# A change to a kernel

A Trainium2 kernel in raw Bass. Each change is traced through the code before it is run; then its result is given, and at the end why.

## The inputs

From the reference program:

~~~python
kernel_name = 'mk_flamingo_gated_d1_seqx_r4_9ecc74'
~~~

The reference program's inputs, by name, type and shape:

~~~text
x: float32 [16, 128, 512]
ctx_2048: float32 [16, 128, 512]
g_xattn: float32 [1]
g_ffn: float32 [1]
L0_xattn_Wq: float32 [128, 128]
L0_xattn_bq: float32 [128]
L0_xattn_Wk: float32 [128, 128]
L0_xattn_bk: float32 [128]
L0_xattn_Wv: float32 [128, 128]
L0_xattn_bv: float32 [128]
L0_xattn_Wo: float32 [128, 128]
L0_xattn_bo: float32 [128]
L0_ffn_gate_up_packed: int32 [2816, 64]
L0_ffn_gate_up_scales: float16 [4, 2816]
L0_ffn_down_packed: int32 [512, 176]
L0_ffn_down_scales: float16 [11, 512]
~~~

## The kernel

This version passes the check below. Parts that the changes do not touch are left out, as marked.

~~~python
from contextlib import ExitStack
import numpy as np
import concourse.bass as bass
from concourse import mybir
ALU = mybir.AluOpType
ACT = mybir.ActivationFunctionType
AXIS_X = mybir.AxisListType.X
F32 = mybir.dt.float32
F32R = mybir.dt.float32r
BF16 = mybir.dt.bfloat16
F16 = mybir.dt.float16
FP8E3 = mybir.dt.float8e3
U32 = mybir.dt.uint32
P = 128
B = 16
T = 512
HEADS = 8
KC = P // HEADS
ROT = KC // 2
KT = T // P
INNER = 1408
IT = INNER // P
GU = 2 * INNER // P
LN_EPS = 1e-5
RMS_EPS = 1e-6
SCORE_SCALE = KC ** -0.5
STACK = 64
MAX_ROWS = 2
DATA_ROWS = 3 * KC
QUAD = 4
QUADS = HEADS // QUAD
PAIRS = HEADS // 2
GROUP = 4
GU_COLS = 2 * INNER
GU_WORDS, DN_WORDS = KT * GU_COLS // 4, IT * T // 4
BIT_STEPS = 3
DN_AT, GU_AT = 2, 3
X_GAIN = 2.0 ** 11
SLOTS = 2 * QUADS * KT
SPANS = QUADS * KT
ST_BANKS, S_BANKS = 3, 2
X_TILES, C_TILES, PROBS = 8, 4, 3
MIX_AT, ROT_AT, PASS_AT, V_AT = 3, 2, 5, 11
AHEAD_PROJ = 3
IMG_ROWS, K_ROW0 = 102, 49
STEP_ROWS = 6
def score_of(slot):
    return slot // KT, slot % KT
def weight_of(slot):
    span, jj = divmod(slot, 2)
    quad, kt = divmod(span, KT)
    return span, quad, kt, jj
# ... lines 53 to 71 left out
def score_items():
    return [("score", b, slot) for b in range(B) for slot in range(SLOTS)]
ST_NO = {item: n for n, item in enumerate(transposed_items())}
S_NO = {item: n for n, item in enumerate(score_items())}
def attend(nc, d, keep):
    with ExitStack() as ctx:
        sb = lambda name, shape, dt: ctx.enter_context(nc.sbuf_tensor(name, shape, dt))
        ps = lambda name, shape, dt: ctx.enter_context(nc.psum_tensor(name, shape, dt))
        sem = lambda name: ctx.enter_context(nc.semaphore(name))
        two = range(2)
# ... lines 82 to 84 left out
        bias = sb("qk_bias", [P, 2], F32)
        scale = sb("qk_scale", [P, 1], F32)
        bias_v = sb("bias_v", [P, 1], F32)
        ones_row = sb("ones_row", [1, P], F32)
        cos, sin = sb("cos", [P, T], F32), sb("sin", [P, T], F32)
        bias_o, gate_bias = sb("bias_o", [P, 1], F32), sb("gate_bias", [P, 1], F32)
        gate_in = sb("gate_in", [1, 2], F32)
        xt = [sb(f"xt{n}", [P, T], F32) for n in range(X_TILES - 2)] + keep["x_last"]
        ct = [sb(f"ct{n}", [P, T], F32) for n in range(C_TILES)]
        xn = sb("xn", [P, T], F32)
        stats, moments, rstd = sb("stats", [P, 6], F32), sb("moments", [P, 2], F32), sb("rstd", [P, 1], F32)
        variance, power = sb("variance", [P, 1], F32), keep["power"]
        neg_mean = sb("neg_mean", [P, 1], F32)
        proj = sb("proj", [P, 2, T], F32)
        swap, turned = sb("swap", [P, T], F32), sb("turned", [P, T], F32)
        split_head = sb("split_head", [P, 2, T], F32R)
        split_rest = sb("split_rest", [P, 2, T], F32R)
        qk_stack = [sb(f"qk_stack{p}", [P, 2, PAIRS, T], F32R) for p in two]
# ... lines 103 to 117 left out
        st_ps = [ps(f"st_ps{r}", [P, T], F32) for r in range(ST_BANKS)]
# ... lines 119 to 147 left out
        st_full = sem("st_full")
        st_read = sem("st_read")
        s_full = sem("s_full")
        s_read = sem("s_read")
        swapped = sem("swapped")
        cosine = sem("cosine")
        sine = sem("sine")
        rotated = sem("rotated")
        pass_head = sem("pass_head")
        pass_rest = sem("pass_rest")
        rot_head = sem("rot_head")
        rot_rest = sem("rot_rest")
        stored = [sem(f"stored_{w}") for w in ("rot", "pass")]
        half_in = [[sem(f"half_in{p}{h}") for h in two] for p in two]
        max_head = [sem(f"max_head{h}") for h in two]
        max_rest = [sem(f"max_rest{h}") for h in two]
# ... lines 164 to 176 left out
        WEIGHTS, TABLES = 16 * 3, 16 * 2
        PARTS = 16 * 4
        HALF = 16 * 2
        turn = lambda n: n // 2 + 1
# ... lines 181 to 183 left out
        with nc.Block() as block:
            def load_inputs(sp, n):
                if n >= X_TILES:
                    sp.wait_ge(x_stored[n % 2], turn(n - X_TILES) * 16)
                sp.dma_start(xt[n % X_TILES][:], d["x"][n]).then_inc(x_in[n % X_TILES], 16)
                if n >= C_TILES:
                    sp.wait_ge(st_full, ST_NO["v", n - C_TILES] + 1)
                sp.dma_start(ct[n % C_TILES][:], d["ctx"][n]).then_inc(c_in[n % C_TILES], 16)
            def swap_partners(sp, n):
                sp.wait_ge(st_read, ST_NO["rot", n] + 1)
                if n:
                    sp.wait_ge(rot_rest, n)
                for at in range(0, P, 64):
                    for to, source in ((at, at + 32), (at + 32, at)):
                        sp.dma_start(swap[to:to + 32, :], proj[source:source + 32, 0, :]).then_inc(swapped, 16)
            def store_head(sp, n, w):
                sp.wait_ge((rot_head, pass_head)[w], n + 1)
                rows = lambda first, count: image[n, first:first + STEP_ROWS * count:STEP_ROWS].rearrange("r h t -> r (h t)")
                tile = split_head[:, w, :].bitcast(F32)
                sp.dma_start(rows(3 * w + 1, 16), tile).then_inc(stored[w], 16)
                sp.dma_start(rows(3 * w, 8), tile[halves[0]]).then_inc(stored[w], 16)
                sp.dma_start(rows(K_ROW0 + 3 * w + 2, 8), tile[halves[1]]).then_inc(stored[w], 16)
            def store_rest(sp, n, w):
                sp.wait_ge((rot_rest, pass_rest)[w], n + 1)
                rows = image[n, 3 * w + 2:3 * w + 2 + STEP_ROWS * 16:STEP_ROWS].rearrange("r h t -> r (h t)")
                sp.dma_start(rows, split_rest[:, w, :].bitcast(F32)).then_inc(stored[w], 16)
            def load_half(sp, n, h):
                p = n % 2
                for w in two:
                    sp.wait_ge(stored[w], PARTS * (n + 1))
                if n >= 2:
                    sp.wait_ge(st_full, last_weight(n - 2, h))
                for odd in two:
                    rows = qk_stack[p][STACK * odd:STACK * odd + DATA_ROWS, :, columns(h), :].bitcast(F32)
                    heads = slice(odd * PAIRS + 2 * h, odd * PAIRS + 2 * h + 2)
                    both = image[n, 0:2 * K_ROW0, heads, :].rearrange("(s r) j t -> r s (j t)", s=2)[0:DATA_ROWS]
                    sp.dma_start(rows.rearrange("r s j t -> r s (j t)"), both).then_inc(half_in[p][h], 16)
            def store_max(sp, n, h):
                sp.wait_ge(max_line[h], n + 1)
                out = max_dram[n, h].rearrange("r o i (b e) -> b (r o i) e", e=32)
                sp.dma_start(out, max_lines[h][:].bitcast(F32)).then_inc(max_out[h], 16)
            def load_max(sp, n, h):
                sp.wait_ge(max_out[h], 16 * (n + 1))
                for odd in two:
                    row = STACK * odd + DATA_ROWS
                    sp.dma_start(q_stack[n % 2][row:row + MAX_ROWS, columns(h), :].bitcast(F32).rearrange("r j t -> r (j t)"),
                                 max_dram[n, h, :, odd].rearrange("r i e -> r (i e)")).then_inc(max_in[n % 2][h], 16)
            def gather_sums(sp, b, h):
                sp.wait_ge(pv_out[h], b + 1)
                if b:
                    sp.wait_ge(inverse_out, 16 * QUADS * b)
                first = KC if h == 0 else 0
                sp.dma_start(sums[64 * h:64 * h + 64, :], pv_sb[h][b % 2][first:P:2 * KC, :]).then_inc(sums_in[h], 16)
            def merge_quads(sp, b):
                sp.wait_ge(sums_in[0], 16 * (b + 1))
                for j in range(QUAD):
                    rows = slice(2 * KC * j + KC, 2 * KC * (j + 1))
                    sp.dma_start(pv_sb[0][b % 2][rows, :], pv_sb[1][b % 2][rows, :]).then_inc(merged[b % 2], 16)
            def store_inverse(sp, b):
                sp.wait_ge(inverses, b + 1)
                for h in two:
                    sp.dma_start(inv_dram[b, :, h, :], sums[64 * h:64 * h + 64, :]).then_inc(inverse_out, 16)
            def load_inverse(sp, b):
                sp.wait_ge(inverse_out, 16 * QUADS * (b + 1))
                if b:
                    sp.wait_ge(heads_ok, b)
                sp.dma_start(scale_of[:], inv_dram[b].rearrange("j h t -> (j h) t").unsqueeze(1).to_broadcast(
                    [HEADS, KC, T])).then_inc(inverse_in, 16)
            def store_x(sp, b):
                sp.wait_ge(x_ok, b + 1)
                if b >= 2:
                    sp.wait_ge(x_stored[b % 2], turn(b - 2) * 16)
                sp.dma_start(keep["x_dram"][b], xt[b % X_TILES][:]).then_inc(x_stored[b % 2], 16)
            def load_down_scale(sp, t):
                if t >= 2:
                    sp.wait_ge(dn_product, t - 1)
                sp.dma_start(dn_sc16[t % 2][:], d["down_scales"][t].rearrange("(a h) -> a h", a=1).to_broadcast([P, T])).then_inc(dn_sc_in[t % 2], 16)
            def sync_step(sp, b):
                nxt, proj_n = b + 1 < B, b + AHEAD_PROJ
                store_max(sp, b, 1)
                if nxt:
                    load_half(sp, b + 1, 1)
                load_max(sp, b, 1)
                if proj_n < B:
                    swap_partners(sp, proj_n)
                if b:
                    gather_sums(sp, b - 1, 1)
                    merge_quads(sp, b - 1)
                if b >= 2:
                    store_x(sp, b - 2)
                if b:
                    store_inverse(sp, b - 1)
                if nxt:
                    store_max(sp, b + 1, 0)
                if proj_n < B:
                    store_head(sp, proj_n, 1)
                if nxt:
                    load_max(sp, b + 1, 0)
                if b + 2 < B:
                    load_half(sp, b + 2, 0)
                if b:
                    load_inverse(sp, b - 1)
                if proj_n < B:
                    store_rest(sp, proj_n, 1)
                if b + 5 < B:
                    load_inputs(sp, b + 5)
                gather_sums(sp, b, 0)
                if proj_n < B:
                    store_head(sp, proj_n, 0)
                    store_rest(sp, proj_n, 0)
                if b < 2:
                    load_down(sp, b)
                if 1 <= b <= IT:
                    load_down_scale(sp, b - 1)
                if GU_AT <= b < GU_AT + 2:
                    load_gate_up(sp, b - GU_AT)
            def load_down(sp, half):
                rows = d["down_packed"].rearrange("(t c) w -> c t w", t=IT)
                words = dn_bits[halves[half], :].rearrange("c (t w) -> c t w", t=IT)
                sp.dma_start(words, rows).then_inc(dn_in, 16)
            def load_gate_up(sp, half):
                rows = d["gate_up_packed"].rearrange("(k c) w -> c k w", k=KT)
                words = gu_bits[halves[half], :].rearrange("c (k w) -> c k w", k=KT)
                sp.dma_start(words, rows).then_inc(gu_in, 16)
            @block.sync
            def _(sp):
                load_inputs(sp, 0)
                for out, name in ((wq, "wqT"), (wk, "wkT"), (bias, "qk_bias")):
                    sp.dma_start(out[:], d[name]).then_inc(weights_in, 16)
                for out, name in ((cos, "cos"), (sin, "sin")):
                    sp.dma_start(out[:], d[name]).then_inc(table_in, 16)
                load_inputs(sp, 1)
                load_inputs(sp, 2)
                load_inputs(sp, 3)
                swap_partners(sp, 0)
                for w in (1, 0):
                    store_head(sp, 0, w)
                    store_rest(sp, 0, w)
                sp.wait_ge(ones_set, 2)
                load_half(sp, 0, 0)
                swap_partners(sp, 1)
                load_half(sp, 0, 1)
                for w in (1, 0):
                    store_head(sp, 1, w)
                    store_rest(sp, 1, w)
                swap_partners(sp, 2)
                store_max(sp, 0, 0)
                load_half(sp, 1, 0)
                load_max(sp, 0, 0)
                for w in (1, 0):
                    store_head(sp, 2, w)
                    store_rest(sp, 2, w)
                load_inputs(sp, 4)
                for b in range(B):
                    sync_step(sp, b)
                gather_sums(sp, B - 1, 1)
                merge_quads(sp, B - 1)
                store_x(sp, B - 2)
                store_inverse(sp, B - 1)
                load_inverse(sp, B - 1)
                store_x(sp, B - 1)
# ... lines 345 to 393 left out
            def values(pe, b, span, part):
                quad, kt = divmod(span, KT)
                at = b * SPANS + span
                cols = halves_t[part]
                pe.wait_ge(st_read, ST_NO["weight", b, 4 * span + 3] + 1)
                if kt == 0 and part == 0:
                    if quad == 0:
                        pe.wait_ge(st_read, ST_NO["v", b] + 1)
                        if b == 0:
                            pe.wait_ge(consts, 6)
                        if b:
                            pe.wait_ge(pv_out[1], b)
                    else:
                        pe.wait_ge(pv_out[0], b + 1)
                for j in range(QUAD):
                    last = nc.tensor.matmul(pv_ps[2 * KC * j:2 * KC * (j + 1), cols], v_ones[b % 2][:, kt, j, quad, :],
                                            probs[at % PROBS][:, j, cols], start=(kt == 0 and part == 0), stop=(kt == KT - 1 and part == 1))
                if part == 1:
                    last.then_inc(pv_done, 1)
            def mix(pe, b):
                out = st_bank(pe, ("mix", b))
                pe.wait_ge(heads_ok, b + 1)
                nc.tensor.matmul(out[:], wo[:], heads_out[:], start=True, stop=True).then_inc(st_full, 1)
# ... lines 417 to 436 left out
            def _(pe):
                pe.wait_ge(weights_in, WEIGHTS)
                project_rot(pe, 0)
                project_pass(pe, 0)
                project_rot(pe, 1)
                project_pass(pe, 1)
                pe.wait_ge(wv_in, 16)
                project_v(pe, 0)
                project_rot(pe, 2)
                project_pass(pe, 2)
                pe.wait_ge(wo_in, 16 * 4)
                pe.wait_ge(gates_in, 32)
                pe.wait_ge(consts, 5)
                nc.tensor.matmul(pv_ps[:, 0:1], wo[:], bias_v[:], start=True, stop=True).then_inc(spread, 1)
                nc.tensor.matmul(pv_ps[:, 2:4], ones_row[:], gate_in[:], start=True, stop=True).then_inc(spread, 1)
                for slot in range(SLOTS):
                    score(pe, 0, slot)
                for b in range(B):
                    tensor_step(pe, b)
                values(pe, B - 1, SPANS - 2, 1)
                for part in two:
                    values(pe, B - 1, SPANS - 1, part)
                mix(pe, B - 2)
                mix(pe, B - 1)
            def bias_rot(act, n):
                item = ST_NO["rot", n]
                act.wait_ge(st_full, item + 1)
                if n:
                    act.wait_ge(cosine, n)
                    act.wait_ge(swapped, 64 * n)
                nc.scalar.activation(proj[:, 0], st_ps[item % ST_BANKS][:], ACT.Identity, bias=bias[:, 0:1],
                                     scale=scale[:]).then_inc(st_read, 1)
            def bias_pass(act, n):
                item = ST_NO["pass", n]
                act.wait_ge(st_full, item + 1)
                if n:
                    act.wait_ge(pass_rest, n)
                nc.scalar.activation(proj[:, 1], st_ps[item % ST_BANKS][:], ACT.Identity, bias=bias[:, 1:2],
                                     scale=scale[:]).then_inc(st_read, 1)
            def exponential(act, b, tile):
                item = ST_NO["weight", b, tile]
                span, odd = tile // 4, tile % 2
                at = b * SPANS + span
                act.wait_ge(st_full, item + 1)
                if tile % 4 == 0 and at >= PROBS:
                    act.wait_ge(pv_done, at - PROBS + 1)
                nc.scalar.activation(probs[at % PROBS][:, tile % 4, :], st_ps[item % ST_BANKS][:], ACT.Exp).then_inc(st_read, 1)
            def values_out(act, b, h):
                act.wait_ge(pv_done, b * SPANS + (h + 1) * KT)
                if b >= 2:
                    act.wait_ge(heads_ok, b - 1)
                nc.scalar.activation(pv_sb[h][b % 2][:], pv_ps[:], ACT.Copy).then_inc(pv_out[h], 1)
            def take_v(act, n):
                item = ST_NO["v", n]
                act.wait_ge(st_full, item + 1)
                if n == 0:
                    act.wait_ge(ones_set, 4)
                if n >= 2:
                    act.wait_ge(pv_done, (n - 1) * SPANS)
                out = v_ones[n % 2][:].rearrange("p k j q (a c) -> p (k j) (q a) c", a=2)[:, :, 0:4:3, :]
                nc.scalar.activation(out, st_ps[item % ST_BANKS][:].rearrange("p (x q c) -> p x q c", q=QUADS, c=KC), ACT.Copy).then_inc(st_read, 1)
            def gate(act, b):
                item = ST_NO["mix", b]
                act.wait_ge(st_full, item + 1)
                if b:
                    act.wait_ge(x_ok, b)
                else:
                    act.wait_ge(consts, 6)
                nc.scalar.activation(attn[:], st_ps[item % ST_BANKS][:], ACT.Identity, bias=gate_bias[:],
                                     scale=keep["gates"][:, 0:1]).then_inc(st_read, 1)
            def scalar_step(act, b):
                for slot in range(SLOTS):
# ... lines 509 to 516 left out
                    if slot == MIX_AT and b >= 2:
                        gate(act, b - 2)
                    if slot == ROT_AT and b + AHEAD_PROJ < B:
                        bias_rot(act, b + AHEAD_PROJ)
                    if slot == PASS_AT and b + AHEAD_PROJ < B:
                        bias_pass(act, b + AHEAD_PROJ)
            @block.scalar
            def _(act):
                nc.scalar.preload_act_table_set("exp_and_others")
                act.dma_start(wv[:], d["wvT"]).then_inc(wv_in, 16)
                for n, name in enumerate(("g_xattn", "g_ffn")):
                    act.dma_start(gate_in[:, n:n + 1], d[name].rearrange("(a n) -> a n", a=1)).then_inc(gates_in, 16)
                act.wait_ge(consts, 4)
                for n in range(AHEAD_PROJ):
                    if n == 2:
                        take_v(act, 0)
                    bias_rot(act, n)
                    bias_pass(act, n)
                    if n == 0:
                        for out, name in ((wo, "woT"), (keep["ident"], "ident")):
                            act.dma_start(out[:], d[name]).then_inc(wo_in, 16)
                        for out, name in ((bias_v, "bv"), (bias_o, "bo")):
                            act.dma_start(out[:], d[name].rearrange("(p a) -> p a", a=1)).then_inc(wo_in, 16)
                        act.dma_start(gu_sc16[:], d["gate_up_scales"]).then_inc(scales_in, 16)
                act.wait_ge(spread, 2)
                nc.scalar.activation(keep["gates"][:], pv_ps[:, 2:4], ACT.Tanh).then_inc(gated, 1)
                for b in range(B):
                    scalar_step(act, b)
                values_out(act, B - 1, 1)
                for b in (B - 2, B - 1):
                    gate(act, b)
            def rotate_own(engine, ops, n):
                engine.wait_ge(st_read, ST_NO["rot", n] + 1)
                if n:
                    engine.wait_ge(rotated, n)
                ops.tensor_tensor(turned[:], proj[:, 0], cos[:], ALU.mult).then_inc(cosine, 1)
            def rotate_partner(engine, ops, n):
                engine.wait_ge(swapped, 64 * (n + 1))
                ops.tensor_tensor(swap[:], swap[:], sin[:], ALU.mult).then_inc(sine, 1)
                engine.wait_ge(cosine, n + 1)
                engine.wait_ge(sine, n + 1)
                ops.tensor_tensor(swap[:], swap[:], turned[:], ALU.add).then_inc(rotated, 1)
            def rest_rot(engine, ops, n):
                engine.wait_ge(rot_head, n + 1)
                if n:
                    engine.wait_ge(stored[0], PARTS * n)
                ops.tensor_tensor(split_rest[:, 0], swap[:], split_head[:, 0].bitcast(F32), ALU.subtract).then_inc(rot_rest, 1)
            def rest_pass(engine, ops, n):
                engine.wait_ge(pass_head, n + 1)
                if n:
                    engine.wait_ge(stored[1], PARTS * n)
                ops.tensor_tensor(split_rest[:, 1], proj[:, 1], split_head[:, 1].bitcast(F32), ALU.subtract).then_inc(pass_rest, 1)
            def inverse_dev(pool, n):
                pool.wait_ge(stat, n * 2 + 2)
                if n:
                    pool.wait_ge(normed, n)
                nc.gpsimd.tensor_scalar(variance[:], moments[:, 1:2], LN_EPS, None, ALU.add).then_inc(guarded, 1)
                pool.wait_ge(guarded, n + 1)
                if n == 0:
                    pool.wait_ge(power_set, 1)
                nc.gpsimd.tensor_tensor(rstd[:], variance[:], power[:, 0:1], ALU.pow).then_inc(dev, 1)
            def normalise(engine, ops, n):
                engine.wait_ge(dev, n + 1)
                engine.wait_ge(negated, n + 1)
                if n:
                    engine.wait_ge(st_full, ST_NO["pass", n - 1] + 1)
                ops.tensor_scalar(xn[:], xt[n % X_TILES][:], neg_mean[:], rstd[:], ALU.add, ALU.mult).then_inc(normed, 1)
# ... lines 584 to 589 left out
            def residual(engine, ops, b):
                engine.wait_ge(st_read, ST_NO["mix", b] + 1)
                x = xt[b % X_TILES]
                ops.tensor_tensor(x[:], x[:], attn[:], ALU.add).then_inc(x_ok, 1)
            def statistics(dve, n):
                dve.wait_ge(x_in[n % X_TILES], 16 * (n // X_TILES + 1))
                if n:
                    dve.wait_ge(normed, n)
                nc.vector.bn_stats(stats[:], xt[n % X_TILES][:]).then_inc(stat, 1)
                dve.wait_ge(stat, n * 2 + 1)
                nc.vector.bn_aggr(moments[:], stats[:]).then_inc(stat, 1)
                dve.wait_ge(stat, n * 2 + 2)
                nc.vector.tensor_scalar(neg_mean[:], moments[:, 0:1], -1.0, None, ALU.mult).then_inc(negated, 1)
            def head_rot(engine, ops, n):
                engine.wait_ge(rotated, n + 1)
                if n:
                    engine.wait_ge(stored[0], PARTS * n)
                ops.tensor_copy(split_head[:, 0], swap[:]).then_inc(rot_head, 1)
            def head_pass(engine, ops, n):
                engine.wait_ge(st_read, ST_NO["pass", n] + 1)
                if n:
                    engine.wait_ge(stored[1], PARTS * n)
                ops.tensor_copy(split_head[:, 1], proj[:, 1]).then_inc(pass_head, 1)
            def maxima(dve, n, slot):
                item = S_NO["score", n, slot]
                j, qt = score_of(slot)
                dve.wait_ge(s_full, item + 1)
                out = max_rows[j // 2][:, 0].bitcast(F32).rearrange("p (o j k) -> p o j k", o=2, j=2)[:, :, j % 2, qt]
                nc.vector.tensor_reduce(out, s_ps[item % S_BANKS][:], AXIS_X, ALU.max).then_inc(s_read, 1)
            def turn_max(dve, n, h):
                dve.wait_ge(s_read, S_NO["score", n, (h + 1) * SLOTS // QUADS - 1] + 1)
# ... lines 621 to 670 left out
            def _(dve):
                nc.vector.memset(scale[halves[0], :], SCORE_SCALE).then_inc(consts, 1)
                nc.vector.memset(scale[halves[1], :], 1.0).then_inc(consts, 1)
                statistics(dve, 0)
                dve.wait_ge(weights_in, WEIGHTS)
                dve.wait_ge(consts, 2)
                for column in two:
                    nc.vector.tensor_scalar(bias[:, column:column + 1], bias[:, column:column + 1], scale[:], None,
                                            ALU.mult).then_inc(consts, 1)
                normalise(dve, nc.vector, 0)
                nc.vector.memset(ones_row[:], 1.0).then_inc(consts, 1)
                statistics(dve, 1)
                dve.wait_ge(table_in, TABLES)
                rotate_own(dve, nc.vector, 0)
                head_pass(dve, nc.vector, 0)
                normalise(dve, nc.vector, 1)
                rest_pass(dve, nc.vector, 0)
                statistics(dve, 2)
                rotate_partner(dve, nc.vector, 0)
                head_rot(dve, nc.vector, 0)
                rest_rot(dve, nc.vector, 0)
                rotate_own(dve, nc.vector, 1)
                head_pass(dve, nc.vector, 1)
                rest_pass(dve, nc.vector, 1)
                normalise(dve, nc.vector, 2)
                for slot in range(SLOTS):
                    maxima(dve, 0, slot)
                    if slot == 1:
                        statistics(dve, 3)
                    if slot == 7:
                        turn_max(dve, 0, 0)
                dve.wait_ge(gated, 1)
                nc.vector.scalar_tensor_tensor(gate_bias[:], pv_ps[:, 0:1], bias_o[:], keep["gates"][:, 0:1], ALU.add,
                                               ALU.mult).then_inc(consts, 1)
                dve.wait_ge(scales_in, 16)
                nc.vector.tensor_scalar(keep["gu_sc"][:, :, 0:IT], gu_sc16[:, :, 0:IT], 4.0 / X_GAIN, None, ALU.mult).then_inc(scales_ok, 1)
                nc.vector.tensor_scalar(keep["gu_sc"][:, :, IT:GU], gu_sc16[:, :, IT:GU], 16.0 / X_GAIN, None, ALU.mult).then_inc(scales_ok, 1)
                for b in range(B):
                    vector_step(dve, b)
                invert_sums(dve, B - 1)
                scale_heads(dve, nc.vector, B - 1)
                residual(dve, nc.vector, B - 1)
            def pool_step(pool, b):
                proj_n = b + AHEAD_PROJ
                if b >= 2:
                    residual(pool, nc.gpsimd, b - 2)
                if proj_n < B:
                    rotate_own(pool, nc.gpsimd, proj_n)
                    rotate_partner(pool, nc.gpsimd, proj_n)
                    head_rot(pool, nc.gpsimd, proj_n)
                    rest_rot(pool, nc.gpsimd, proj_n)
                    head_pass(pool, nc.gpsimd, proj_n)
                    rest_pass(pool, nc.gpsimd, proj_n)
                if b + 4 < B:
                    inverse_dev(pool, b + 4)
                    normalise(pool, nc.gpsimd, b + 4)
# ... lines 727 to 743 left out
            def _(pool):
                nc.gpsimd.memset(power[:], -0.5).then_inc(power_set, 1)
                for tile in k_stack:
                    nc.gpsimd.memset(tile.bitcast(F32), 1.0).then_inc(ones_set, 1)
                inverse_dev(pool, 0)
                for tile in v_ones:
                    nc.gpsimd.memset(tile[:], 1.0).then_inc(ones_set, 1)
                for n in (1, 2):
                    inverse_dev(pool, n)
                pool.wait_ge(table_in, TABLES)
                rotate_partner(pool, nc.gpsimd, 1)
                head_rot(pool, nc.gpsimd, 1)
                rest_rot(pool, nc.gpsimd, 1)
                rotate_own(pool, nc.gpsimd, 2)
                head_pass(pool, nc.gpsimd, 2)
                rest_pass(pool, nc.gpsimd, 2)
                rotate_partner(pool, nc.gpsimd, 2)
                head_rot(pool, nc.gpsimd, 2)
                rest_rot(pool, nc.gpsimd, 2)
                inverse_dev(pool, 3)
                normalise(pool, nc.gpsimd, 3)
                for b in range(B):
                    pool_step(pool, b)
                residual(pool, nc.gpsimd, B - 2)
BANKS = 4
NT = (B // GROUP) * IT
LAG = 2
H_RING = 3
STATS_AT, EVAC_AT, SQUARE_AT, ROOT_AT, NORM_AT, OUT_AT, TURN_AT = 1, 2, 3, 5, 6, 6, 9
def feed_forward(nc, d, keep):
    with ExitStack() as ctx:
        sb = lambda name, shape, dt: ctx.enter_context(nc.sbuf_tensor(name, shape, dt))
        ps = lambda name, shape, dt: ctx.enter_context(nc.psum_tensor(name, shape, dt))
        sem = lambda name: ctx.enter_context(nc.semaphore(name))
        two = range(2)
# ... lines 779 to 804 left out
        turned = sem("turned3")
# ... lines 806 to 826 left out
        stored = [sem(f"stored3{p}") for p in two]
# ... lines 828 to 831 left out
            def _(sp):
                def load(g):
                    sp.dma_start(xg[g % 3][:], keep["x_dram"][g * GROUP:(g + 1) * GROUP].rearrange("j p t -> p j t")).then_inc(xg_in[g % 3], 16)
                def store(g):
                    for j in range(GROUP):
                        sp.wait_ge(y_ok, g * GROUP + j + 1)
                        sp.dma_start(d["out"][g * GROUP + j], y_out[g % 2][:, j]).then_inc(stored[g % 2], 16)
                load(0)
                for stored_p in keep["x_stored"]:
                    sp.wait_ge(stored_p, 16 * (B // 2))
                load(1)
                load(2)
                store(0)
                load(3)
                for g in range(1, groups):
                    store(g)
                for p in two:
                    sp.wait_ge(stored[p], 16 * B // 2)
# ... lines 850 to 869 left out
            def statistics(dve, g, j):
                if j == 0:
                    dve.wait_ge(xg_in[g % 3], 16 * (g // 3 + 1))
                nc.vector.bn_stats(stats[:, j, :], xg[g % 3][:, j, :]).then_inc(stat, 1)
                dve.wait_ge(stat, 2 * (g * GROUP + j) + 1)
                if g:
                    dve.wait_ge(normed, g * GROUP)
                nc.vector.bn_aggr(moments[:, j, :], stats[:, j, :]).then_inc(stat, 1)
# ... lines 878 to 889 left out
            def normalise(engine, ops, g, j):
                engine.wait_ge(inv, g + 1)
                if g:
                    engine.wait_ge(turned, g * KT)
                ops.tensor_scalar(xn[:, j, :], xg[g % 3][:, j, :], moments[:, j, 0:1], rstd[:, 1, j:j + 1],
                                  ALU.subtract, ALU.mult).then_inc(normed, 1)
            def input_rest(dve, g, k):
                dve.wait_ge(x_heads, g * KT + k + 1)
                nc.vector.tensor_tensor(x_rest[g % 2][:, k], gu_ps[k][:], x_head[g % 2][:, k], ALU.subtract).then_inc(x_rests, 1)
# ... lines 899 to 945 left out
            def _(dve):
                for j in range(GROUP):
                    statistics(dve, 0, j)
                for j in range(GROUP):
                    normalise(dve, nc.vector, 0, j)
                for k in range(KT):
                    input_rest(dve, 0, k)
                for T_ in range(NT + 1):
                    vector_step(dve, T_)
                gain(dve, groups - 1)
                for j in range(GROUP):
                    finish(dve, groups - 1, j, y_ps)
# ... lines 958 to 976 left out
            def _(pool):
                invert_dev(pool, 0)
                for T_ in range(NT):
                    pool_step(pool, T_)
                root(pool, groups - 1)
# ... lines 982 to 1037 left out
            def _(act):
                nc.scalar.preload_act_table_set("silu_and_others")
                for k in range(KT):
                    input_head(act, 0, k)
                for T_ in range(NT + 1):
                    scalar_step(act, T_)
                for j in range(GROUP):
                    wait_y(act, groups - 1, j)
                    square(act, groups - 1, j, y_ps)
# ... lines 1047 to 1088 left out
            def _(pe):
                for k in range(KT):
                    turn_inputs(pe, 0, k)
                for T_ in range(NT + LAG):
                    g, t = divmod(T_, IT)
                    if T_ < NT:
                        for n in range(2 * KT):
                            gate_up(pe, T_, n)
                    if g + 1 < groups and t == TURN_AT:
                        for k in range(KT):
                            turn_inputs(pe, g + 1, k)
                    if T_ >= LAG:
                        project_down(pe, T_ - LAG)
def build(nc, d):
    with ExitStack() as ctx:
        sb = lambda name, shape, dt: ctx.enter_context(nc.sbuf_tensor(name, shape, dt))
        keep = {
# ... lines 1106 to 1110 left out
            "x_stored": [ctx.enter_context(nc.semaphore(f"x_stored{p}")) for p in range(2)],
# ... lines 1112 to 1114 left out
            "image": nc.dram_tensor("image", [B, IMG_ROWS, HEADS, T], F32).ap(),
            "max_dram": nc.dram_tensor("max_scratch", [B, QUADS, MAX_ROWS, 2, 2 * KT, P], F32).ap(),
            "inv_dram": nc.dram_tensor("inverse_scratch", [B, QUAD, QUADS, T], F32).ap(),
            "x_dram": nc.dram_tensor("x_scratch", [B, P, T], F32).ap(),
# ... lines 1119 to 1121 left out
def kernel(**inputs):
    import concourse.bacc as bacc
    from concourse.bass_utils import run_bass_kernel_spmd
    a = {k: np.ascontiguousarray(v) for k, v in inputs.items()}
    theta = (1.0 / np.float32(10000.0) ** (np.arange(0, ROT, 2, dtype=np.float32) / np.float32(ROT))).astype(np.float32)
    angle = np.arange(T, dtype=np.float32)[None, :] * np.concatenate([theta, theta])[:, None]
    turn = np.concatenate([-np.ones(ROT // 2, np.float32), np.ones(ROT // 2, np.float32)])[:, None]
    cos, sin = np.cos(angle), np.sin(angle) * turn
    order = np.array([[(2 * j + odd) * KC + w * ROT + c for c in range(ROT) for odd in range(2) for j in range(PAIRS)]
                      for w in range(2)]).reshape(P)
    bq, bk = (a[n][order].reshape(2, P // 2) for n in ("L0_xattn_bq", "L0_xattn_bk"))
    lanes = np.arange(P).reshape(QUADS, QUAD, KC).transpose(1, 0, 2).reshape(P)
# ... lines 1134 to 1138 left out
    by_row = lambda table: np.concatenate([np.repeat(t, HEADS, axis=0) for t in (table[:, place], table)]).astype(np.float32)
    arrays = {
# ... lines 1141 to 1144 left out
        "gate_up_packed": by_input(a["L0_ffn_gate_up_packed"][rows]),
        "gate_up_scales": np.ascontiguousarray(a["L0_ffn_gate_up_scales"][:, rows].reshape(KT, GU, P).transpose(2, 0, 1)),
        "down_packed": by_input(a["L0_ffn_down_packed"][place]), "down_scales": np.ascontiguousarray(a["L0_ffn_down_scales"][:, place]),
        "cos": by_row(cos), "sin": by_row(sin),
        "ident": np.eye(P, dtype=np.float32),
    }
    nc = bacc.Bacc("TRN2", target_bir_lowering=False, num_devices=1)
    d = {name: nc.dram_tensor(name + "_dram", v.shape, mybir.dt.from_np(v.dtype), kind="ExternalInput").ap()
         for name, v in arrays.items()}
    d["out"] = nc.dram_tensor("out_dram", (B, P, T), F32, kind="ExternalOutput").ap()
# ... lines 1155 to 1158 left out
~~~

## The check

Each version is built for the chip and then run in the instruction-level simulator with its race detector on. The run must end, and the outputs must be finite and agree with the reference within bounds. A version can fail by a data race, a semaphore race, a deadlock, NaN or inf, wrong values, a read of memory that it has not written, or a refusal by the build. The simulator fills memory that was never written with NaN and refuses most reads of bytes that still belong to an earlier tile.

## Change 1, to the kernel above

~~~diff
--- before.py
+++ after.py
@@ -86,7 +86,7 @@
         scale = sb("qk_scale", [P, 1], F32)
         bias_v = sb("bias_v", [P, 1], F32)
         ones_row = sb("ones_row", [1, P], F32)
-        cos, sin = sb("cos", [P, T], F32), sb("sin", [P, T], F32)
+        cos, sin = sb("cos", [P, T], F32), sb("sin", [P, 2, T], F32)
         bias_o, gate_bias = sb("bias_o", [P, 1], F32), sb("gate_bias", [P, 1], F32)
         gate_in = sb("gate_in", [1, 2], F32)
         xt = [sb(f"xt{n}", [P, T], F32) for n in range(X_TILES - 2)] + keep["x_last"]
@@ -95,8 +95,8 @@
         stats, moments, rstd = sb("stats", [P, 6], F32), sb("moments", [P, 2], F32), sb("rstd", [P, 1], F32)
         variance, power = sb("variance", [P, 1], F32), keep["power"]
         neg_mean = sb("neg_mean", [P, 1], F32)
-        proj = sb("proj", [P, 2, T], F32)
-        swap, turned = sb("swap", [P, T], F32), sb("turned", [P, T], F32)
+        proj = [sb(f"proj{p}", [P, 2, T], F32) for p in two]
+        cross = sb("cross", [P, 2, T], F32)
         split_head = sb("split_head", [P, 2, T], F32R)
         split_rest = sb("split_rest", [P, 2, T], F32R)
         qk_stack = [sb(f"qk_stack{p}", [P, 2, PAIRS, T], F32R) for p in two]
@@ -149,15 +149,12 @@
         st_read = sem("st_read")
         s_full = sem("s_full")
         s_read = sem("s_read")
-        swapped = sem("swapped")
+        crossed = sem("crossed")
         cosine = sem("cosine")
-        sine = sem("sine")
-        rotated = sem("rotated")
-        pass_head = sem("pass_head")
-        pass_rest = sem("pass_rest")
-        rot_head = sem("rot_head")
-        rot_rest = sem("rot_rest")
-        stored = [sem(f"stored_{w}") for w in ("rot", "pass")]
+        rotated = [sem(f"rotated{w}") for w in two]
+        heads = [sem(f"head{w}") for w in two]
+        rests = [sem(f"rest{w}") for w in two]
+        stored = [sem(f"stored{w}") for w in two]
         half_in = [[sem(f"half_in{p}{h}") for h in two] for p in two]
         max_head = [sem(f"max_head{h}") for h in two]
         max_rest = [sem(f"max_rest{h}") for h in two]
@@ -189,22 +186,15 @@
                 if n >= C_TILES:
                     sp.wait_ge(st_full, ST_NO["v", n - C_TILES] + 1)
                 sp.dma_start(ct[n % C_TILES][:], d["ctx"][n]).then_inc(c_in[n % C_TILES], 16)
-            def swap_partners(sp, n):
-                sp.wait_ge(st_read, ST_NO["rot", n] + 1)
-                if n:
-                    sp.wait_ge(rot_rest, n)
-                for at in range(0, P, 64):
-                    for to, source in ((at, at + 32), (at + 32, at)):
-                        sp.dma_start(swap[to:to + 32, :], proj[source:source + 32, 0, :]).then_inc(swapped, 16)
             def store_head(sp, n, w):
-                sp.wait_ge((rot_head, pass_head)[w], n + 1)
+                sp.wait_ge(heads[w], n + 1)
                 rows = lambda first, count: image[n, first:first + STEP_ROWS * count:STEP_ROWS].rearrange("r h t -> r (h t)")
                 tile = split_head[:, w, :].bitcast(F32)
                 sp.dma_start(rows(3 * w + 1, 16), tile).then_inc(stored[w], 16)
                 sp.dma_start(rows(3 * w, 8), tile[halves[0]]).then_inc(stored[w], 16)
                 sp.dma_start(rows(K_ROW0 + 3 * w + 2, 8), tile[halves[1]]).then_inc(stored[w], 16)
             def store_rest(sp, n, w):
-                sp.wait_ge((rot_rest, pass_rest)[w], n + 1)
+                sp.wait_ge(rests[w], n + 1)
                 rows = image[n, 3 * w + 2:3 * w + 2 + STEP_ROWS * 16:STEP_ROWS].rearrange("r h t -> r (h t)")
                 sp.dma_start(rows, split_rest[:, w, :].bitcast(F32)).then_inc(stored[w], 16)
             def load_half(sp, n, h):
@@ -258,45 +248,41 @@
                 if t >= 2:
                     sp.wait_ge(dn_product, t - 1)
                 sp.dma_start(dn_sc16[t % 2][:], d["down_scales"][t].rearrange("(a h) -> a h", a=1).to_broadcast([P, T])).then_inc(dn_sc_in[t % 2], 16)
+            def store_projections(sp, n):
+                for w in two:
+                    store_head(sp, n, w)
+                    store_rest(sp, n, w)
             def sync_step(sp, b):
                 nxt, proj_n = b + 1 < B, b + AHEAD_PROJ
-                store_max(sp, b, 1)
                 if nxt:
                     load_half(sp, b + 1, 1)
+                store_max(sp, b, 1)
+                if b + 5 < B:
+                    load_inputs(sp, b + 5)
                 load_max(sp, b, 1)
-                if proj_n < B:
-                    swap_partners(sp, proj_n)
                 if b:
                     gather_sums(sp, b - 1, 1)
                     merge_quads(sp, b - 1)
-                if b >= 2:
-                    store_x(sp, b - 2)
-                if b:
                     store_inverse(sp, b - 1)
                 if nxt:
                     store_max(sp, b + 1, 0)
-                if proj_n < B:
-                    store_head(sp, proj_n, 1)
+                if b + 2 < B:
+                    load_half(sp, b + 2, 0)
                 if nxt:
                     load_max(sp, b + 1, 0)
-                if b + 2 < B:
-                    load_half(sp, b + 2, 0)
                 if b:
                     load_inverse(sp, b - 1)
-                if proj_n < B:
-                    store_rest(sp, proj_n, 1)
-                if b + 5 < B:
-                    load_inputs(sp, b + 5)
-                gather_sums(sp, b, 0)
-                if proj_n < B:
-                    store_head(sp, proj_n, 0)
-                    store_rest(sp, proj_n, 0)
+                if b >= 2:
+                    store_x(sp, b - 2)
                 if b < 2:
                     load_down(sp, b)
                 if 1 <= b <= IT:
                     load_down_scale(sp, b - 1)
                 if GU_AT <= b < GU_AT + 2:
                     load_gate_up(sp, b - GU_AT)
+                gather_sums(sp, b, 0)
+                if proj_n < B:
+                    store_projections(sp, proj_n)
             def load_down(sp, half):
                 rows = d["down_packed"].rearrange("(t c) w -> c t w", t=IT)
                 words = dn_bits[halves[half], :].rearrange("c (t w) -> c t w", t=IT)
@@ -315,24 +301,15 @@
                 load_inputs(sp, 1)
                 load_inputs(sp, 2)
                 load_inputs(sp, 3)
-                swap_partners(sp, 0)
-                for w in (1, 0):
-                    store_head(sp, 0, w)
-                    store_rest(sp, 0, w)
+                store_projections(sp, 0)
                 sp.wait_ge(ones_set, 2)
-                load_half(sp, 0, 0)
-                swap_partners(sp, 1)
-                load_half(sp, 0, 1)
-                for w in (1, 0):
-                    store_head(sp, 1, w)
-                    store_rest(sp, 1, w)
-                swap_partners(sp, 2)
+                for h in two:
+                    load_half(sp, 0, h)
+                store_projections(sp, 1)
                 store_max(sp, 0, 0)
                 load_half(sp, 1, 0)
                 load_max(sp, 0, 0)
-                for w in (1, 0):
-                    store_head(sp, 2, w)
-                    store_rest(sp, 2, w)
+                store_projections(sp, 2)
                 load_inputs(sp, 4)
                 for b in range(B):
                     sync_step(sp, b)
@@ -458,20 +435,12 @@
                     values(pe, B - 1, SPANS - 1, part)
                 mix(pe, B - 2)
                 mix(pe, B - 1)
-            def bias_rot(act, n):
-                item = ST_NO["rot", n]
+            def bias_half(act, n, w):
+                item = ST_NO[("rot", "pass")[w], n]
                 act.wait_ge(st_full, item + 1)
-                if n:
-                    act.wait_ge(cosine, n)
-                    act.wait_ge(swapped, 64 * n)
-                nc.scalar.activation(proj[:, 0], st_ps[item % ST_BANKS][:], ACT.Identity, bias=bias[:, 0:1],
-                                     scale=scale[:]).then_inc(st_read, 1)
-            def bias_pass(act, n):
-                item = ST_NO["pass", n]
-                act.wait_ge(st_full, item + 1)
-                if n:
-                    act.wait_ge(pass_rest, n)
-                nc.scalar.activation(proj[:, 1], st_ps[item % ST_BANKS][:], ACT.Identity, bias=bias[:, 1:2],
+                if n >= 2:
+                    act.wait_ge(rests[w], n - 1)
+                nc.scalar.activation(proj[n % 2][:, w], st_ps[item % ST_BANKS][:], ACT.Identity, bias=bias[:, w:w + 1],
                                      scale=scale[:]).then_inc(st_read, 1)
             def exponential(act, b, tile):
                 item = ST_NO["weight", b, tile]
@@ -517,9 +486,9 @@
                     if slot == MIX_AT and b >= 2:
                         gate(act, b - 2)
                     if slot == ROT_AT and b + AHEAD_PROJ < B:
-                        bias_rot(act, b + AHEAD_PROJ)
+                        bias_half(act, b + AHEAD_PROJ, 0)
                     if slot == PASS_AT and b + AHEAD_PROJ < B:
-                        bias_pass(act, b + AHEAD_PROJ)
+                        bias_half(act, b + AHEAD_PROJ, 1)
             @block.scalar
             def _(act):
                 nc.scalar.preload_act_table_set("exp_and_others")
@@ -530,8 +499,8 @@
                 for n in range(AHEAD_PROJ):
                     if n == 2:
                         take_v(act, 0)
-                    bias_rot(act, n)
-                    bias_pass(act, n)
+                    bias_half(act, n, 0)
+                    bias_half(act, n, 1)
                     if n == 0:
                         for out, name in ((wo, "woT"), (keep["ident"], "ident")):
                             act.dma_start(out[:], d[name]).then_inc(wo_in, 16)
@@ -545,27 +514,24 @@
                 values_out(act, B - 1, 1)
                 for b in (B - 2, B - 1):
                     gate(act, b)
-            def rotate_own(engine, ops, n):
-                engine.wait_ge(st_read, ST_NO["rot", n] + 1)
+            def rotate(engine, ops, n):
+                engine.wait_ge(st_read, ST_NO["pass", n] + 1)
                 if n:
-                    engine.wait_ge(rotated, n)
-                ops.tensor_tensor(turned[:], proj[:, 0], cos[:], ALU.mult).then_inc(cosine, 1)
-            def rotate_partner(engine, ops, n):
-                engine.wait_ge(swapped, 64 * (n + 1))
-                ops.tensor_tensor(swap[:], swap[:], sin[:], ALU.mult).then_inc(sine, 1)
+                    engine.wait_ge(rotated[1], n)
+                tile = proj[n % 2]
+                ops.tensor_tensor(cross[:], tile[:], sin[:], ALU.mult).then_inc(crossed, 1)
+                engine.wait_ge(crossed, n + 1)
+                ops.tensor_tensor(tile[:], tile[:], cos[:].unsqueeze(1).to_broadcast([P, 2, T]), ALU.mult).then_inc(cosine, 1)
                 engine.wait_ge(cosine, n + 1)
-                engine.wait_ge(sine, n + 1)
-                ops.tensor_tensor(swap[:], swap[:], turned[:], ALU.add).then_inc(rotated, 1)
-            def rest_rot(engine, ops, n):
-                engine.wait_ge(rot_head, n + 1)
+                for w in two:
+                    ops.tensor_tensor(tile[:, w], tile[:, w], cross[:, 1 - w], ALU.add).then_inc(rotated[w], 1)
+            def split(engine, ops, n, w):
+                engine.wait_ge(rotated[w], n + 1)
                 if n:
-                    engine.wait_ge(stored[0], PARTS * n)
-                ops.tensor_tensor(split_rest[:, 0], swap[:], split_head[:, 0].bitcast(F32), ALU.subtract).then_inc(rot_rest, 1)
-            def rest_pass(engine, ops, n):
-                engine.wait_ge(pass_head, n + 1)
-                if n:
-                    engine.wait_ge(stored[1], PARTS * n)
-                ops.tensor_tensor(split_rest[:, 1], proj[:, 1], split_head[:, 1].bitcast(F32), ALU.subtract).then_inc(pass_rest, 1)
+                    engine.wait_ge(stored[w], PARTS * n)
+                ops.tensor_copy(split_head[:, w], proj[n % 2][:, w]).then_inc(heads[w], 1)
+                engine.wait_ge(heads[w], n + 1)
+                ops.tensor_tensor(split_rest[:, w], proj[n % 2][:, w], split_head[:, w].bitcast(F32), ALU.subtract).then_inc(rests[w], 1)
             def inverse_dev(pool, n):
                 pool.wait_ge(stat, n * 2 + 2)
                 if n:
@@ -600,16 +566,6 @@
                 nc.vector.bn_aggr(moments[:], stats[:]).then_inc(stat, 1)
                 dve.wait_ge(stat, n * 2 + 2)
                 nc.vector.tensor_scalar(neg_mean[:], moments[:, 0:1], -1.0, None, ALU.mult).then_inc(negated, 1)
-            def head_rot(engine, ops, n):
-                engine.wait_ge(rotated, n + 1)
-                if n:
-                    engine.wait_ge(stored[0], PARTS * n)
-                ops.tensor_copy(split_head[:, 0], swap[:]).then_inc(rot_head, 1)
-            def head_pass(engine, ops, n):
-                engine.wait_ge(st_read, ST_NO["pass", n] + 1)
-                if n:
-                    engine.wait_ge(stored[1], PARTS * n)
-                ops.tensor_copy(split_head[:, 1], proj[:, 1]).then_inc(pass_head, 1)
             def maxima(dve, n, slot):
                 item = S_NO["score", n, slot]
                 j, qt = score_of(slot)
@@ -680,18 +636,12 @@
                 normalise(dve, nc.vector, 0)
                 nc.vector.memset(ones_row[:], 1.0).then_inc(consts, 1)
                 statistics(dve, 1)
+                normalise(dve, nc.vector, 1)
                 dve.wait_ge(table_in, TABLES)
-                rotate_own(dve, nc.vector, 0)
-                head_pass(dve, nc.vector, 0)
-                normalise(dve, nc.vector, 1)
-                rest_pass(dve, nc.vector, 0)
+                rotate(dve, nc.vector, 0)
+                for w in two:
+                    split(dve, nc.vector, 0, w)
                 statistics(dve, 2)
-                rotate_partner(dve, nc.vector, 0)
-                head_rot(dve, nc.vector, 0)
-                rest_rot(dve, nc.vector, 0)
-                rotate_own(dve, nc.vector, 1)
-                head_pass(dve, nc.vector, 1)
-                rest_pass(dve, nc.vector, 1)
                 normalise(dve, nc.vector, 2)
                 for slot in range(SLOTS):
                     maxima(dve, 0, slot)
@@ -715,12 +665,9 @@
                 if b >= 2:
                     residual(pool, nc.gpsimd, b - 2)
                 if proj_n < B:
-                    rotate_own(pool, nc.gpsimd, proj_n)
-                    rotate_partner(pool, nc.gpsimd, proj_n)
-                    head_rot(pool, nc.gpsimd, proj_n)
-                    rest_rot(pool, nc.gpsimd, proj_n)
-                    head_pass(pool, nc.gpsimd, proj_n)
-                    rest_pass(pool, nc.gpsimd, proj_n)
+                    rotate(pool, nc.gpsimd, proj_n)
+                    for w in two:
+                        split(pool, nc.gpsimd, proj_n, w)
                 if b + 4 < B:
                     inverse_dev(pool, b + 4)
                     normalise(pool, nc.gpsimd, b + 4)
@@ -751,15 +698,10 @@
                 for n in (1, 2):
                     inverse_dev(pool, n)
                 pool.wait_ge(table_in, TABLES)
-                rotate_partner(pool, nc.gpsimd, 1)
-                head_rot(pool, nc.gpsimd, 1)
-                rest_rot(pool, nc.gpsimd, 1)
-                rotate_own(pool, nc.gpsimd, 2)
-                head_pass(pool, nc.gpsimd, 2)
-                rest_pass(pool, nc.gpsimd, 2)
-                rotate_partner(pool, nc.gpsimd, 2)
-                head_rot(pool, nc.gpsimd, 2)
-                rest_rot(pool, nc.gpsimd, 2)
+                for n in (1, 2):
+                    rotate(pool, nc.gpsimd, n)
+                    for w in two:
+                        split(pool, nc.gpsimd, n, w)
                 inverse_dev(pool, 3)
                 normalise(pool, nc.gpsimd, 3)
                 for b in range(B):
@@ -1125,9 +1067,10 @@
     a = {k: np.ascontiguousarray(v) for k, v in inputs.items()}
     theta = (1.0 / np.float32(10000.0) ** (np.arange(0, ROT, 2, dtype=np.float32) / np.float32(ROT))).astype(np.float32)
     angle = np.arange(T, dtype=np.float32)[None, :] * np.concatenate([theta, theta])[:, None]
-    turn = np.concatenate([-np.ones(ROT // 2, np.float32), np.ones(ROT // 2, np.float32)])[:, None]
-    cos, sin = np.cos(angle), np.sin(angle) * turn
-    order = np.array([[(2 * j + odd) * KC + w * ROT + c for c in range(ROT) for odd in range(2) for j in range(PAIRS)]
+    table = lambda turned, still: np.concatenate([turned[:ROT // 2], np.full((ROT // 2, T), still, np.float32)])
+    cos, sin = table(np.cos(angle), 1.0), table(np.sin(angle), 0.0)
+    lane = lambda w, c: w * ROT // 2 + c if c < ROT // 2 else ROT // 2 + w * ROT // 2 + c
+    order = np.array([[(2 * j + odd) * KC + lane(w, c) for c in range(ROT) for odd in range(2) for j in range(PAIRS)]
                       for w in range(2)]).reshape(P)
     bq, bk = (a[n][order].reshape(2, P // 2) for n in ("L0_xattn_bq", "L0_xattn_bk"))
     lanes = np.arange(P).reshape(QUADS, QUAD, KC).transpose(1, 0, 2).reshape(P)
@@ -1145,7 +1088,7 @@
         "gate_up_packed": by_input(a["L0_ffn_gate_up_packed"][rows]),
         "gate_up_scales": np.ascontiguousarray(a["L0_ffn_gate_up_scales"][:, rows].reshape(KT, GU, P).transpose(2, 0, 1)),
         "down_packed": by_input(a["L0_ffn_down_packed"][place]), "down_scales": np.ascontiguousarray(a["L0_ffn_down_scales"][:, place]),
-        "cos": by_row(cos), "sin": by_row(sin),
+        "cos": by_row(cos), "sin": np.ascontiguousarray(np.stack([by_row(sin), by_row(-sin)], axis=1)),
         "ident": np.eye(P, dtype=np.float32),
     }
     nc = bacc.Bacc("TRN2", target_bir_lowering=False, num_devices=1)
~~~

### Trace

1. Hunks in order.
 - `sin` becomes [P, 2, T]; `proj` becomes two tiles [P, 2, T]; `swap` and `turned` give way to `cross` [P, 2, T].
 - Semaphores: `swapped`, `sine` and the single `rotated`, `pass_head`, `rot_head` and so on give way to `crossed` and the lists `rotated`, `heads`, `rests`, `stored`.
 - `swap_partners` goes; `store_head` and `store_rest` wait on `heads[w]` and `rests[w]`.
 - `sync_step` is reordered: `load_half(b+1,1)`, `store_max(b,1)`, `load_inputs(b+5)`, `load_max(b,1)`, and so on; `store_x` moves later; stores of projections go last.
 - The sync prologue is reordered around `store_projections`.
 - `bias_rot` and `bias_pass` become `bias_half`; the rotate and split helpers are rewritten; the DVE and Pool prologues and `pool_step` follow.
 - Host: new channel order, new tables, stacked `sin`.

2. Is the channel order a permutation with the right partners? ROT=8, KC=16. `lane(0,c)` gives 0..3 for c<4 and 4+0+c = 8..11 otherwise; `lane(1,c)` gives 4..7 and 4+4+c = 12..15. All 16 lanes appear once. Partners c and c+4 now sit at the same row in w=0 and w=1, so no partition move is needed.

3. Do the tables compute the rotation? `theta` has 4 entries, `table` gives 8 rows, and `by_row` repeats by 8 for each of two parts: 128 rows. `cross[:,0]` = x0·sin and `cross[:,1]` = −x1·sin. The add `tile[:, w] + cross[:, 1 - w]` gives x0·cos − x1·sin and x1·cos + x0·sin. Rows with c≥4 take 1 and 0. `np.stack(..., axis=1)` gives [128, 2, 512], equal to `sin[:]`. The values are right.

4. Who guards `proj`? `bias_half(n,w)` rewrites `proj[n % 2][:, w]` after `rests[w] >= n-1`, the subtract of n−2. That subtract follows `heads[w]`, then `rotated[w]`, `cosine` and `crossed` of n−2. For n=2 the value is 1; for n=3 it is 2; for n=15 it is 14. Within `rotate`, the in-place product follows `crossed >= n+1`, and the adds follow `cosine >= n+1`. The product with a zero-step `cos` view is an ordinary SBUF read pattern on DVE and Pool.

5. Who guards `cross` at the DVE to Pool hand-over? `rotate(pool, 1)` waits for `rotated[1] >= 1`, the second DVE add. The first add, which reads `cross[:, 1]`, precedes it on DVE. The Trainium skill states the VectorE queue is strict FIFO (PSUM page, engine vs sequencer instructions), so the first add is over too. The same fact puts the first `rotated[0]` increment ahead of Pool's.

6. Can `heads` or `rests` counts be met by the wrong engine? Pool's increment for n=1 follows `stored[w] >= 64`. Four DMAs of 16 make 64, and these were issued after `heads[w] >= 1` and `rests[w] >= 1`. The hand-over holds.

7. Operand space: before, proj 4096 + swap 2048 + turned 2048 + sin 2048 = 10240 B per partition; after, 8192 + 4096 + 4096 = 16384 B. Growth is 6144 B. The total cannot be formed, since many allocations are left out.

8. Prologue for deadlock. DVE: `normalise(1)` needs `dev >= 2` (Pool `inverse_dev(1)`, needing `stat >= 4`, already given) and st_full of pass 0. Then `rotate(0)` and `split(0, w)` have no `stored` wait. `statistics(2)` gives `stat` 6, which frees Pool's `inverse_dev(2)`. Pool `split(1, w)` needs `stored` 64 from `store_projections(0)`; `split(2, w)` needs 128 from `store_projections(1)`. Sync reaches both, with `load_half(0, h)` needing only 64 and `ones_set` 2. `store_max(0, 0)` needs DVE's turn at slot 7, fed by scores that need half loads already issued. `load_inputs(4)` waits for v item 0, projected early. The prologue runs through.

9. First trip, `sync_step(sp, 0)`. `load_half(1, 1)` waits for `stored >= 128`: met. `store_max(0, 1)` waits for `max_line[1] >= 1`, from the scores of slots 8..15 of batch 0, which PE issues before its loop. Then `load_inputs(sp, 5)`: n=5 is below X_TILES=8, but is at least C_TILES=4, so it runs `sp.wait_ge(st_full, ST_NO["v", n - C_TILES] + 1)`, for v of batch 1. Only afterwards comes `load_max(sp, 0, 1)`.

10. When does PE project v of batch 1? The bodies of `tensor_step`, `scalar_step` and `transposed_items` are left out, so the place is drawn from printed lines. The PE prologue issues only `project_v(pe, 0)`. After the loop only one part of span 6 and both of span 7 of batch 15 remain, so values of batch b+1 start soon after step b+1 begins and need `st_read` past v of b+1. One v per step therefore makes v of b+1 belong to step b. The constants are `MIX_AT, ROT_AT, PASS_AT, V_AT = 3, 2, 5, 11`; the printed ACT lines use the first three as slots of the step, so v goes at slot 11.

11. What precedes slot 11? `weight_of(slot)` gives span = slot // 2 and quad = span // 4, so quad 1 starts at slot 8. Weights of slots 8 to 10 come before v in the item order. `load_max(0, 1)` writes rows `q_stack[0][row:row + MAX_ROWS, columns(1), :]`, the maximum rows for heads of half 1, under `max_in[0][1]`. The weight product of quad 1 takes these rows as part of its stack. `weigh` is left out, but a correct version has to wait for that DMA, and the kernel before the change passes.

12. Does this close a cycle? Sync stands at st_full of v 1; PE stands at slot 8 for `max_in[0][1]`; `load_max(0, 1)` is behind sync's wait and no other queue issues it. PE cannot reach slot 11. In the kernel before, `load_inputs(b + 5)` stood after `load_max(b, 1)`, `load_max(b + 1, 0)` and `load_half(b + 2, 0)`, the last needing the final weight of half 0, so the v wait came when PE could reach it. The move takes it ahead of the DMA that PE needs.

13. Remaining waits of the reordered step. `x_stored` for n=8 (b=3) waits for `store_x(0)`, issued in `sync_step(2)`: earlier, no trouble. `load_half(b+1, 1)` before `store_max` needs weights of b−1 and the `stored` counts of b+1: harmless. `store_projections` last needs Pool's split of b+3, whose `stored` count comes from the previous trip: harmless.

14. Weighing. The rotation arithmetic and buffer guards hold, and the in-order add pair on DVE is the riskiest new access. The `load_inputs(b+5)` move closes a cycle at b=0 on every schedule, resting on the slot of v as read from V_AT=11. The forecast is a hang in the first trip, with sync at v 1 and PE at the quad 1 weights.

Verdict before the run: it deadlocks (chance of passing: 7 in 100).

### Result

The version deadlocked.

~~~text
DeadlockException: Deadlock detected!
simulate(): machine quiescent with 15 timeline(s) still parked — deadlock:
  Core 0: PE waits for SP, SP waits for PE.
  Core 0: PE is stuck at I-1138 (EventSemaphore, just before kernel.py:369): max_in01 (Sem167) is 0 and must be >= 32. SP I-132 (DMACopy, kernel.py:219) would add 16, but comes 1 instruction after I-130, where SP is stuck; 15 more instructions would add to it.
  Core 0: SP
~~~

## Trying a fix

Steps 9 to 12 of the trace found this: PE needs `max_in01` at 32 and reads 0, while its increment, SP I-132, sits behind SP's stuck I-130. The message is cut after "SP". `load_inputs(sp, b + 5)` must follow `load_max` and the sum and inverse DMAs.

~~~diff
--- before.py
+++ after.py
@@ -258,6 +258,4 @@
                     load_half(sp, b + 1, 1)
                 store_max(sp, b, 1)
-                if b + 5 < B:
-                    load_inputs(sp, b + 5)
                 load_max(sp, b, 1)
                 if b:
@@ -275,4 +273,6 @@
                 if b >= 2:
                     store_x(sp, b - 2)
+                if b + 5 < B:
+                    load_inputs(sp, b + 5)
                 if b < 2:
                     load_down(sp, b)
~~~

Both DMAs of `load_max(sp, 0, 1)` now precede the wait for v of batch 1, so PE can pass the quad 1 weights. The later place also keeps sums, inverses and `store_x` ahead of that wait, as before the change. No count or space total moves. The remaining risk is the `cross` hand-over from DVE to Pool, or `store_projections` standing last in the step. Both look ordered, so a pass is likely. Chance of passing: 82 in 100.

The patched version passed the check.

The pass, in the simulator and not on a chip, confirms that the moved call closed the cycle, and neither risk named in the forecast showed. The patch cures the fault and gives up the early issue of the `x` and `ctx` loads. "`load_inputs(sp, b + 5)` must follow `load_max` and the sum and inverse DMAs" holds as shown for `load_max` only; for the sum and inverse DMAs it rests on left-out lines such as `vector_step`, and no run tested it.

## Why change 1 failed

The deciding rule comes from the code: a blocking wait on an in-order queue must not precede the DMA that its own producer needs. Before the change, `load_inputs(sp, b + 5)` stood behind both `load_max` calls of the step, which kept the rule.

A chip would hang too: the Trainium skill's page on debugging hangs lists unsatisfiable semaphore waits as a cause. This was not run on a chip.

The trace in hindsight. The forecast of the trace was right: step 12 decided it, on steps 9 to 11.

Steps 10 and 11 rested on left-out lines: the place of v came from `V_AT` = 11, and the wait in `weigh` was assumed. The message settles the wait on the maximum rows. It does not print SP's wait, but it leaves only one. I-132 is the first of the 16 DMAs that add to `max_in01`, so it belongs to `load_max(sp, 0, 1)`, and SP is stuck just ahead of it on something that PE must give. In `sync_step(sp, 0)` the only such wait ahead of that DMA is the one on `st_full` for v of batch 1, in `load_inputs(sp, 5)`. The pass after that call alone was moved bears this out. The exact slot of v is not printed; the message shows only that PE reaches v of batch 1 after the wait on `max_in01`.

The patched version keeps the new rotation, tables and `cross`, so the hand-over of step 5, whose add pair step 14 called the riskiest new access, did not fail the check.

To carry over. When a load is moved earlier on an in-order DMA queue, list each wait inside it and check that the engine that satisfies it needs no DMA now queued behind that wait, starting at the first trip where the guard applies.
